# A change to a kernel

A Trainium2 kernel in raw Bass. Each change is traced through the code before it is run; then its result is given, and at the end why.

## The inputs

From the reference program:

~~~python
kernel_name = 'mk_xattn_ffn_d1_seqx_r4_282c24'
~~~

The reference program's inputs, by name, type and shape:

~~~text
x: float32 [32, 256, 256]
ctx_1024: float32 [32, 120, 256]
L0_xattn_Wq: float32 [256, 256]
L0_xattn_Wk: float32 [256, 256]
L0_xattn_Wv: float32 [256, 256]
L0_xattn_Wp: float32 [256, 256]
L0_xattn_bp: float32 [256]
L0_ffn_norm_weight: float32 [256]
L0_ffn_router_weight: float32 [16, 256]
L0_ffn_router_bias: float32 [16]
L0_ffn_fc1_weight: float32 [16, 1024, 256]
L0_ffn_fc1_bias: float32 [16, 1024]
L0_ffn_fc2_weight: float32 [16, 256, 1024]
L0_ffn_fc2_bias: float32 [16, 256]
~~~

## The kernel

This version passes the check below. Parts that the changes do not touch are left out, as marked.

~~~python
import concourse.bass as bass
from concourse import mybir
from contextlib import ExitStack
FP32 = mybir.dt.float32
FP32R = mybir.dt.float32r
BF16 = mybir.dt.bfloat16
FP16 = mybir.dt.float16
I32 = mybir.dt.int32
U32 = mybir.dt.uint32
ALU = mybir.AluOpType
ACT = mybir.ActivationFunctionType
AX = mybir.AxisListType
P = 128
B, S, D = 32, 256, 256
M = 120
H, DH = 16, 16
KD = D // P
TB = S // P
N = B * S
NT = N // P
E = 16
F = 1024
KF = F // P
CAP = N // E
NC = 8
CT = N // NC
TC = NT // NC
GT = CAP // P
GROUPS = ((0, 2), (2, 4), (4, 8), (8, 12), (12, 16))
SA, SB = 32, 16
EPS = 1e-5
SCALE = DH ** -0.5
HP = P // 2
HN, HALVES, HE = 4, 2, 2
MAX_ROW = 3
NQ = TB * HN
# ... lines 37 to 49 stand in the diff
        return [sb(f"{name}{u}", shape, dt) for u in range(2)]
    wq_sb, wk_sb, wv_sb, wp_sb = (sb(n, [P, KD, D], FP32) for n in ("wq_sb", "wk_sb", "wv_sb", "wp_sb"))
    bp_sb = sb("bp_sb", [P, D], FP32)
# ... lines 53 to 55 left out
    minus_half = sb("minus_half", [P, TB], FP32)
    warm = sb("warm", [P, 1], FP32)
    no_max = sb("no_max", [H, S], FP32)
    ones = sb("ones", [HALVES, H * M], FP32)
    X = pair("X", [P, TB, D], FP32)
# ... lines 61 to 68 left out
    QX = pair("QX", [P, HN * HE, S], FP32R)
    KX = pair("KX", [P, HN, HALVES, HE, M], FP32R)
    VA = pair("VA", [P, H, DH, 2], FP32)
    NM = pair("NM", [P, TB, H], FP32)
    NMT = sb("NMT", [H, S], FP32R)
    PT = pair("PT", [P, H, S], FP32)
    PVS = sb("PVS", [P, 2, 2 * S], FP32)
    OC, RC, RR = (sb(n, [P, KD, S], FP32) for n in ("OC", "RC", "RR"))
    OT = pair("OT", [P, KD, S], FP32)
    X1 = pair("X1", [P, TB, D], FP32)
    bn2, mv2, rstd2 = pair("bn2", [P, TB, 6], FP32), pair("mv2", [P, TB, 2], FP32), pair("rstd2", [P, TB], FP32)
# ... lines 80 to 87 stand in the diff
    key_bank = bank[6]
    query_bank, xn2_bank = bank[7], bank[7]
    wk_loaded, w_loaded = sem("wk_loaded"), sem("w_loaded")
# ... lines 91 to 93 left out
    xn2_stored = [sem(f"xn2_stored{u}") for u in range(2)]
# ... lines 95 to 109 left out
    score_done, exp_ready = sem("score_done"), sem("exp_ready")
    pv_done, pvs0_ready, pvs1_ready = sem("pv_done"), sem("pvs0_ready"), sem("pvs1_ready")
    rr_ready, oT_ready = sem("rr_ready"), sem("oT_ready")
    proj_done, x1_ready = sem("proj_done"), sem("x1_ready")
    stats2_a, stats2_ready = sem("stats2_a"), sem("stats2_ready")
    ve2_ready, rstd2_ready = sem("ve2_ready"), sem("rstd2_ready")
# ... lines 116 to 121 stand in the diff
            eng.wait_ge(s, value)
    def known(b):
        return isinstance(b, int)
    def batch(i, c, off):
        b, j = 2 * i + c - off, i + (c - off) // 2
        return b, (c - off) % 2, j, not known(b) or 0 <= b < B
    def run(eng, step, first, last):
        lo = last + 2 + (last + 2) % 2
        hi = (B + first) // 2 * 2
# ... lines 131 to 139 left out
    def _(sp):
# ... lines 141 to 150 left out
        sp.dma_start(bp_sb[:, :], bp.rearrange("(o d) -> o d", o=1).to_broadcast([P, D])).then_inc(w_loaded, 16)
        load_x(1, 1)
        load_ctx(1, 1)
        sp.dma_start(nw_sb[:, :], nw).then_inc(w_loaded, 16)
        sp.dma_start(rw_sb[:, :, :], rw.rearrange("(k p) e -> p k e", p=P)).then_inc(w_loaded, 16)
        sp.dma_start(rb_sb[:, :], rb.rearrange("(o d) -> o d", o=1).to_broadcast([P, E])).then_inc(w_loaded, 16)
# ... lines 157 to 161 left out
        def hold(s, value):
            wait(sp, s, value)
            if not known(value):
                sp.sem_inc(sp_passed, 1)
        def step(i, c):
# ... lines 167 to 180 left out
            def maxima():
                b, u, j, live = batch(i, c, -1)
                if live:
                    hold(nmT_ready, b + 1)
                    sp.dma_start(QX[u][MAX_ROW:P:HP, :, :].bitcast(FP32), NMT[:, :].bitcast(FP32)).then_inc(max_moved[u], 16)
            def clear_maxima():
                b, u, j, live = batch(i, c, -2)
                if live:
# ... lines 189 to 191 left out
                    sp.dma_start(QX[u][MAX_ROW:P:HP, :, :].bitcast(FP32), no_max[:, :]).then_inc(qx_moved[u], 16)
# ... lines 193 to 218 left out
            def store_x1():
                b, u, j, live = batch(i, c, 2)
                if live:
                    hold(x1_ready, b + 1)
                    sp.dma_start(out[bass.ds(b, 1), :, :].rearrange("o (t p) d -> p (o t) d", p=P),
                                 X1[u][:, :, :]).then_inc(x1_stored[u], 16)
            def store_xn2():
                b, u, j, live = batch(i, c, 4)
                if live:
                    hold(xn2_ready, b + 1)
                    sp.dma_start(xn_table.rearrange("(p t) d -> p t d", t=NT)[:, bass.ds(TB * b, TB), :],
                                 XN2[u][:, :, :]).then_inc(xn2_stored[u], 16)
# ... lines 231 to 245 left out
        for u in range(2):
            sp.wait_ge(x1_stored[u], 16 * (B // 2))
            sp.wait_ge(xn2_stored[u], 16 * (B // 2))
    @block.gpsimd
    def _(pool):
        pool.memset(ident[:, :], 0.0).then_inc(pool_const, 1)
# ... lines 252 to 260 left out
        def step(i, c):
            def deviations(off, mv, ve, rstd, scale, add, stats_ready, ve_ready, rstd_ready):
                b, u, j, live = batch(i, c, off)
                if live:
                    pool.wait_ge(stats_ready, b + 1)
                    pool.sem_inc(pool_passed, 1)
                    pool.tensor_scalar(ve[u][:, :], mv[u][:, :, 1], scale, add, ALU.mult, ALU.add).then_inc(ve_ready, 1)
# ... lines 268 to 275 left out
            def attended():
                b, u, j, live = batch(i, c, 1)
                if live:
                    pool.wait_ge(rr_ready, KD * (b + 1))
                    pool.wait_ge(oc_moved, 16 * (b + 1))
                    wait(pool, proj_done, b - 1)
                    pool.tensor_tensor(OT[u][:, :, :], OC[:, :, :], RR[:, :, :], ALU.mult).then_inc(oT_ready, 1)
            def rows1():
                b, u, j, live = batch(i, c, -2)
                if live:
                    wait(pool, xnT_done, b - 1)
                    pool.wait_ge(rstd1_ready, b + 1)
# ... lines 288 to 294 stand in the diff
                    normalise(X1[u], mv2[u], rstd2[u], XN2[u], xn2_ready)
            def residual():
                b, u, j, live = batch(i, c, -1)
                if live:
                    if known(b) and b == 0:
                        pool.wait_ge(w_loaded, 16 * 7)
                    wait(pool, x1_ready, b - 1)
                    pool.tensor_tensor(XB[u][:, :, :], X[u][:, :, :],
                                       bp_sb[:, :].rearrange("p (o d) -> p o d", o=1).to_broadcast([P, TB, D]),
                                       ALU.add).then_inc(xb_ready, 1)
# ... lines 305 to 311 left out
            deviations(1, mv2, ve2, rstd2, 1.0 + EPS, EPS * EPS, stats2_ready, ve2_ready, rstd2_ready)
        run(pool, step, -2, 2)
    @block.scalar
    def _(act):
        act.wait_ge(pool_const, NCONST)
        act.activation(warm[:, :], minus_half[:, 0:1], ACT.Exp)
        def step(i, c):
            def exp(k):
                b, u, j, live = batch(i, c, 0)
# ... lines 321 to 327 stand in the diff
                if live:
                    act.wait_ge(pv_done, HN * b + 2 * (half + 1))
                    wait(act, oc_moved, 16 * b)
                    wait(act, rc_moved, 16 * b)
                    act.activation(PVS[:, half, :], pv_bank[half][:, :], ACT.Copy).then_inc(ready, 1)
            def rows():
                b, u, j, live = batch(i, c, -2)
                if live:
                    act.wait_ge(xnT_done, b + 1)
                    wait(act, q_done, b - 1)
                    act.activation(XNT[u][:, :, :], xn_bank[:, :], ACT.Copy).then_inc(xnT_ready, 1)
            def maxima():
                b, u, j, live = batch(i, c, -1)
                if live:
# ... lines 342 to 345 left out
                    act.activation(NMT[:, :], max_bank[0:H, 0:S], ACT.Copy).then_inc(nmT_ready, 1)
            def queries():
                b, u, j, live = batch(i, c, -2)
                if live:
# ... lines 350 to 353 left out
                    act.activation(QH[:, :, :], query_bank[:, :], ACT.Copy).then_inc(qh_ready, 1)
            def values():
                b, u, j, live = batch(i, c, -1)
                if live:
                    act.wait_ge(v_done, b + 1)
                    wait(act, pv_done, HN * (b - 1))
                    act.activation(VA[u][0:M, :, :, 0], value_bank[0:M, 0:D], ACT.Copy).then_inc(va_ready, 1)
# ... lines 361 to 372 left out
            def rows2():
                b, u, j, live = batch(i, c, 3)
                if live:
                    act.wait_ge(xn2T_done, b + 1)
                    wait(act, logit_done, b - 1)
# ... lines 378 to 389 left out
            exp(5)
            keep_pv(0, pvs0_ready)
# ... lines 392 to 397 stand in the diff
            queries()
        run(act, step, -2, 3)
    @block.vector
    def _(dve):
        for u in range(2):
            dve.memset(QX[u][:, :, :].bitcast(FP32), 0.0).then_inc(dve_const, 1)
            dve.memset(KX[u][:, :, :, :, :].bitcast(FP32), 0.0).then_inc(dve_const, 1)
        dve.memset(KH[:, :, :, :].bitcast(FP32), 0.0).then_inc(dve_const, 1)
        dve.memset(KL[:, :, :, :].bitcast(FP32), 0.0).then_inc(dve_const, 1)
        def step(i, c):
# ... lines 408 to 415 left out
            def row_sums(g):
                b, u, j, live = batch(i, c, 0)
                if live:
                    if g == 0:
                        dve.wait_ge(rc_moved, 16 * (b + 1))
                        wait(dve, oT_ready, b)
                    dve.reciprocal(RR[:, g, :], RC[:, g, :]).then_inc(rr_ready, 1)
            def low_queries():
                b, u, j, live = batch(i, c, -2)
                if live:
# ... lines 426 to 429 left out
                    dve.tensor_tensor(QL[:, :, :], query_bank[:, :].rearrange("p (e q) -> p e q", q=S),
                                      QH[:, :, :].bitcast(FP32), ALU.subtract).then_inc(ql_ready, 1)
# ... lines 432 to 436 left out
            def keep_logits():
                b, u, j, live = batch(i, c, 4)
                if live:
                    dve.wait_ge(logit_done, b + 1)
                    dve.tensor_tensor(L[:, bass.ds(TB * b, TB), :],
                                      logit_bank[:, 0:TB * E].rearrange("p (t e) -> p t e", e=E),
                                      rb_sb[:, :].rearrange("p (o e) -> p o e", o=1).to_broadcast([P, TB, E]),
                                      ALU.add).then_inc(logit_ready, 1)
            def low_keys():
                b, u, j, live = batch(i, c, -3)
                if live:
# ... lines 448 to 451 left out
                    for f in range(HALVES):
                        own = slice(HP * f, HP * (f + 1))
# ... lines 454 to 456 left out
            def row_max(q):
                b, u, j, live = batch(i, c, -1)
                if live:
                    t, n = q // HN, q % HN
                    dve.wait_ge(smax_done, NQ * b + q + 1)
                    if q == 0:
                        wait(dve, nmT_done, b - 1)
                    dve.tensor_reduce(NM[u][:, t, :].rearrange("p (f n e) -> p n e f", n=HN, e=HE)[:, n, :, :],
                                      smax_bank[q % 2][:, 0:4 * M].rearrange("p (e f m) -> p e f m", f=HALVES, m=M),
                                      axis=AX.X, op=ALU.max, negate=True).then_inc(max_ready, 1)
            def residual():
                b, u, j, live = batch(i, c, 1)
                if live:
                    dve.wait_ge(proj_done, b + 1)
                    dve.wait_ge(xb_ready, b + 1)
                    wait(dve, x1_stored[u], 16 * j)
                    wait(dve, xn2_ready, b - 1)
                    dve.tensor_tensor(X1[u][:, :, :], proj_bank[:, :].rearrange("p (t d) -> p t d", d=D), XB[u][:, :, :],
# ... lines 475 to 489 stand in the diff
    @block.tensor
    def _(pe):
        pe.wait_ge(pool_const, 2)
        pe.wait_ge(wk_loaded, 16)
        def step(i, c):
            def transpose_rows(dst, src, done):
                for k in range(KD):
                    for t in range(TB):
                        ins = pe.transpose(dst[:, k * S + t * P:k * S + (t + 1) * P], src[:, t, k * P:(k + 1) * P],
                                           ident[:, :])
                ins.then_inc(done, 1)
            def keys():
                b, u, j, live = batch(i, c, -3)
                if live:
                    pe.wait_ge(ctx_loaded[u], 16 * (j + 1))
                    if known(b) and b < 3:
                        wait(pe, kl_ready, b)
# ... lines 507 to 513 left out
            def rows():
                b, u, j, live = batch(i, c, -2)
                if live:
                    pe.wait_ge(xn_ready, b + 1)
                    if known(b) and b < 2:
                        wait(pe, xnT_ready, b)
                    elif known(b) and b < 6:
                        pe.wait_ge(nmT_ready, b - 1)
                    else:
                        pe.wait_ge(logit_ready, b - 5)
                    transpose_rows(xn_bank, XN[u], xnT_done)
            def queries():
                b, u, j, live = batch(i, c, -2)
                if live:
# ... lines 528 to 530 left out
                    if known(b) and b < 5:
                        wait(pe, ql_ready, b)
# ... lines 533 to 539 left out
            def values():
                b, u, j, live = batch(i, c, -2)
                if live:
                    pe.wait_ge(ctx_loaded[u], 16 * (j + 1))
                    if known(b) and b < 2:
                        wait(pe, va_ready, b)
# ... lines 546 to 552 left out
            def max_scores(q):
                b, u, j, live = batch(i, c, -1)
                if live:
# ... lines 556 to 561 left out
                    wait(pe, max_ready, NQ * b + q - 1)
# ... lines 563 to 566 left out
            def maxima():
                b, u, j, live = batch(i, c, -1)
                if live:
                    pe.wait_ge(max_ready, NQ * (b + 1))
                    if known(b) and b + 1 >= B:
                        pe.wait_ge(logit_ready, b - 4)
                    else:
                        pe.wait_ge(xnT_ready, b + 2)
                    for t in range(TB):
                        ins = pe.transpose(max_bank[0:H, t * P:(t + 1) * P], NM[u][:, t, :], ident[:, :])
                    ins.then_inc(nmT_done, 1)
            def scores(n, off):
                b, u, j, live = batch(i, c, off)
# ... lines 580 to 590 stand in the diff
                b, u, j, live = batch(i, c, off)
                if live:
                    if k == 0:
                        if known(b) and b + 1 >= B:
# ... lines 595 to 603 left out
                    pe.wait_ge(exp_ready, H // HE * b + 2 * (k + 1))
# ... lines 605 to 622 left out
            def rows2():
                b, u, j, live = batch(i, c, 3)
                if live:
                    pe.wait_ge(xn2_ready, b + 1)
                    if known(b) and b + 4 >= B:
                        pe.wait_ge(ql_ready, B)
                        pe.wait_ge(xn2T_ready, b)
# ... lines 630 to 635 stand in the diff
                    pe.wait_ge(xn2T_ready, b + 1)
                    if known(b) and b + 4 >= B:
                        pe.wait_ge(nmT_ready, B)
                        pe.wait_ge(logit_ready, b)
                    else:
                        pe.wait_ge(nmT_ready, b + 5)
                    for t in range(TB):
                        for k in range(KD):
# ... lines 644 to 650 stand in the diff
            weigh(1, 0)
            max_scores(2)
            max_scores(3)
            scores(3, 0)
            weigh(2, 0)
            max_scores(4)
            max_scores(5)
            rows()
# ... lines 659 to 664 stand in the diff
            router_logits()
            keys()
            scores(0, -1)
            values()
# ... lines 669 to 674 stand in the diff
    n = 2
    for k in range(-(NC - 1), NC):
        pool.wait_ge(consts, n)
# ... lines 678 to 684 left out
def sum_experts(eng, tree, src, ready):
    for k, dst in enumerate(tree):
        w = E >> (k + 1)
        if k:
# ... lines 689 to 706 stand in the diff
    ones16 = sb("ones16", [P, P], FP16)
    spread = sb("spread", [P, E, NC, TC], FP16)
    ends = sb("ends", [P, E, NT], FP16)
    below = sb("below", [P, GT, 4, NT], FP16)
# ... lines 711 to 713 left out
    RI = pair("RI", [P, GT], I32)
    FR, first_place = pair("FR", [P, GT, P], FP32), pair("first_place", [P, GT], FP32)
    before = sb("before", [P, GT, P], FP16)
    picked2 = sb("picked2", [P, 2, GT, P], FP32)
    place = pair("place", [P, GT], FP32)
# ... lines 719 to 731 stand in the diff
    ranked2 = sb("ranked2", [P, 2, CT], FP32)
    cand, missed, both = (sb(n, [P, 1], U32) for n in ("cand", "missed", "both"))
    bit = [sb(f"bit{u}", [P, 1], U32) for u in range(2)]
# ... lines 735 to 739 left out
    HF = [hf4[:, n, :] for n in range(4)]
    RK = [rows2[:, u, :, :] for u in range(2)]
    picked = [picked2[:, u, :, :] for u in range(2)]
    prefix, chosen = ranked2[:, 0, :], ranked2[:, 1, :]
    first_rows = [ranked2[:, u, :].rearrange("p (r w) -> p r w", w=2 * P) for u in range(2)]
# ... lines 745 to 756 stand in the diff
    taken, gates = eq_count.rearrange("p (t e) -> p t e", e=E), gt_count.rearrange("p (j q) -> p j q", j=TC)
    expl = rows2[:, 0, :, :].rearrange("p r w -> p (r w)").rearrange("p (t e) -> p t e", e=E)
    tree_at = rows2[:, 1, :, :].rearrange("p r w -> p (r w)")
    tree, start = [], 0
    for k in range(4):
        w = NT * (E >> (k + 1))
        tree.append(tree_at[:, start:start + w].rearrange("p (t e) -> p t e", t=NT))
        start += w
    xt_bank = bank[0:2]
# ... lines 766 to 778 stand in the diff
    w1_loaded, w2_loaded, c_loaded = sem("w1_loaded"), sem("w2_loaded"), sem("c_loaded")
    w1h_ready, w1l_ready, w2h_ready, w2l_ready = (sem(n) for n in ("w1h_ready", "w1l_ready", "w2h_ready", "w2l_ready"))
# ... lines 781 to 799 left out
    def _(sp):
# ... lines 801 to 808 left out
        def load_b(e, u, first=False):
            if not first:
                sp.wait_ge(y0_ready, e)
            sp.dma_start(B2[u][:, :], b2[bass.ds(e, 1), :].to_broadcast([P, D])).then_inc(b2_loaded[u], 16)
        sp.dma_start(W1[:, :, :], w1T[0:1, :, :].rearrange("o (k p) f -> p (o k) f", p=P)).then_inc(w1_loaded, 16)
        sp.dma_start(W2[:, :, :], w2T[0:1, :, :].rearrange("o (k p) d -> p (o k) d", p=P)).then_inc(w2_loaded, 16)
        sp.dma_start(NW[:, :], nw).then_inc(c_loaded, 16)
        sp.dma_start(B1[:, :], b1).then_inc(c_loaded, 16)
# ... lines 817 to 826 left out
        for e in (2, 0, 1, 3):
            sp.dma_start(slot_table.rearrange("(e c j) w -> e c (j w)", e=E, c=NC)[e], rows[e:P:E, :]).then_inc(early_stored, 16)
# ... lines 829 to 846 left out
    def _(pool):
        def lookup(dst, table, rows, done, gs=range(GT)):
            for g in gs:
                pool.indirect_dma_start(out=dst[:, g, :], out_offset=None, in_=table,
                                        in_offset=bass.IndirectOffsetOnAxis(ap=rows[:, g:g + 1], axis=0)).then_inc(done, 16)
# ... lines 852 to 862 left out
        def add_up(i, u, first):
# ... lines 864 to 868 left out
            for g in range(GT):
                pool.indirect_dma_start(out=out, in_=C[u][:, g, :], in_offset=None, compute_op=ALU.add,
                                        out_offset=bass.IndirectOffsetOnAxis(ap=IO[u][:, g:g + 1], axis=0)) \
                    .then_inc(added, 16)
        pool.tensor_scalar(minus_half_e[:, :], same_e16[:, :], -0.5, 0.0, ALU.mult, ALU.add).then_inc(weights_ready, 1)
        pool.iota(s_col[:, :], pattern=[[1, GT]], base=0, channel_multiplier=GT,
                  allow_small_or_imprecise_dtypes=True).then_inc(rank_consts, 1)
        pool.iota(first_row[:, :, :], pattern=[[0, 1], [NT, E]], base=0, channel_multiplier=0,
                  allow_small_or_imprecise_dtypes=True).then_inc(rank_consts, 1)
        pool.iota(p_row[:, :], pattern=[[1, P]], base=0, channel_multiplier=0,
# ... lines 879 to 885 stand in the diff
        pool.wait_ge(w1h_ready, 2)
        pool.tensor_tensor(W1L[:, :, :], W1[:, :, :], W1H[:, :, :].bitcast(FP32), ALU.subtract).then_inc(w1l_ready, 2)
        pool.wait_ge(w2h_ready, 1)
        pool.tensor_tensor(W2L[:, :, :], W2[:, :, :], W2H[:, :, :].bitcast(FP32), ALU.subtract).then_inc(w2l_ready, 1)
        pool.wait_ge(w1h_ready, 4)
        for k in range(KD):
            pool.tensor_tensor(W1_1[:, 1, k, :, :], W1[:, k, :].rearrange("p (f c) -> p f c", c=P),
                               W1_1[:, 0, k, :, :].bitcast(FP32), ALU.subtract).then_inc(w1l_ready, 1)
        pool.wait_ge(rsm_ready, 1)
        pool.tensor_tensor(probs[:, :, :], expl, rsm[:, :, :].to_broadcast([P, NT, E]), ALU.mult).then_inc(probs_ready, 1)
        pool.wait_ge(first_stored, 16 * FE)
        pool.wait_ge(row_ready, 1)
        def landed(done, count):
            pool.wait_ge(done, 16 * GT * count)
# ... lines 900 to 947 left out
        for g in range(GT):
# ... lines 949 to 951 left out
            pool.indirect_dma_start(out=out, in_=C[1][:, g, :], in_offset=None, compute_op=ALU.add,
                                    out_offset=bass.IndirectOffsetOnAxis(ap=IO[1][:, g:g + 1], axis=0)).then_inc(added, 16)
        pool.wait_ge(added, 16 * GT * E)
    @block.vector
    def _(dve):
        n = [0]
        def then(ins):
            n[0] += 1
            ins.then_inc(step_dve, 1)
# ... lines 961 to 967 stand in the diff
                .then_inc(bit_ready, 1)
            dve.wait_ge(bit_ready, ROUNDS * turn + (r + 2))
            dve.tensor_scalar(both[:, :], cand[:, :], bit[(r + 1) % 2][:, :], None, ALU.bitwise_xor).then_inc(step_dve, 1)
            dve.wait_ge(total_done, ROUNDS * turn + (r + 2))
            dve.tensor_scalar(missed[:, :], cnt_bank[:, 0:1], GMAX if alone else SMAX, bit[r % 2][:, :], ALU.is_lt, ALU.mult) \
                .then_inc(step_dve, 1)
# ... lines 974 to 994 stand in the diff
        dve.wait_ge(bit_ready, 1)
        then(dve.tensor_scalar(cand[:, :], cand_i[:, :].bitcast(U32), bit[0][:, :], None, ALU.bitwise_xor))
        assert n[0] == BASE
# ... lines 998 to 1007 left out
        dve.tensor_scalar(gt, LT, thr, None, ALU.is_gt, ALU.add, accum_out=counts[:, 0:1]).then_inc(step_dve, 1)
        dve.tensor_scalar(eq, LT, thr, None, ALU.is_equal, ALU.add, accum_out=counts[:, 1:2]).then_inc(step_dve, 1)
        n[0] += 2
        dve.wait_ge(step_dve, n[0])
# ... lines 1012 to 1015 left out
        dve.tensor_scalar(need[:, 4:5], need[:, 2:3], need[:, 0:1], float(CAP), ALU.subtract, ALU.add).then_inc(need_ready, 1)
# ... lines 1017 to 1020 left out
        def spread_of(lo, hi):
            dve.tensor_tensor(spread[:, lo:hi, :, :],
                              ident[:, :].rearrange("p (c e o) -> p e c o", e=E, o=1)[:, lo:hi, :, :].to_broadcast([P, hi - lo, NC, TC]),
                              prefix[:, P - 1:CT:P].rearrange("p (a b j) -> p a b j", a=1, b=1).to_broadcast([P, hi - lo, NC, TC]),
                              ALU.mult).then_inc(spread_ready, 1)
        def ends_of(lo, hi, src):
            dve.tensor_copy(ends[:, lo:hi, :], src.rearrange("p (e t) -> p e t", t=NT)).then_inc(ends_ready, 1)
        def tiles(g):
            lo, hi = GROUPS[g]
# ... lines 1030 to 1040 left out
            dve.tensor_copy(row_of[:, lo:hi, :], row_f[:, lo:hi, :]).then_inc(row_ready, 1)
        def gate_values():
# ... lines 1043 to 1050 left out
            dve.tensor_reduce(gate_total[:, :, 0], taken, axis=AX.X, op=ALU.add).then_inc(gate_step, 1)
            dve.wait_ge(gate_step, 2)
            dve.tensor_scalar(no_gate[:, :, :], gate_total[:, :, :], 0.0, None, ALU.is_equal).then_inc(gate_step, 1)
            dve.wait_ge(gate_step, 3)
            dve.tensor_tensor(gate_sum[:, :, :], gate_total[:, :, :], no_gate[:, :, :], ALU.add).then_inc(gate_step, 1)
            dve.wait_ge(gate_step, 4)
            dve.reciprocal(gate_scale[:, :, :], gate_sum[:, :, :]).then_inc(gate_step, 1)
            dve.wait_ge(gate_step, 5)
            dve.tensor_tensor(gates.rearrange("p j (c e) -> p c j e", e=E), probs[:, :, :].rearrange("p (c j) e -> p c j e", j=TC),
                              gate_scale[:, :, :].rearrange("p (c j) o -> p c j o", j=TC).to_broadcast([P, NC, TC, E]),
                              ALU.mult).then_inc(gates_ready, 1)
        def next_rows(e, u):
            dve.tensor_copy(RI[u][:, :], row_of[:, bass.ds(e + 2, 1), :].rearrange("p o r -> p (o r)")).then_inc(ri_ready, 1)
        def numbers(e, u, at):
            tile = tile_of[:, bass.ds(e, 1), :].rearrange("p o r -> p (o r)")
            dve.scalar_tensor_tensor(II[u][:, :], at[u][:, :], float(NT), tile, ALU.mult, ALU.add)
            dve.scalar_tensor_tensor(out_row[:, bass.ds(e, 1), :].rearrange("p o r -> p (o r)"), tile, float(P), at[u][:, :],
                                     ALU.mult, ALU.add).then_inc(idx_ready, 1)
        def count(u, src, at, rs):
# ... lines 1070 to 1106 left out
        def split_1(e, half):
# ... lines 1108 to 1110 left out
            dve.tensor_tensor(W1L[:, :, fs], W1[:, :, fs], W1H[:, :, fs].bitcast(FP32), ALU.subtract).then_inc(w1l_ready, 1)
        def split_2(e):
            dve.wait_ge(w2h_ready, e + 1)
            dve.wait_ge(y_done, e)
            dve.tensor_tensor(W2L[:, :, :], W2[:, :, :], W2H[:, :, :].bitcast(FP32), ALU.subtract).then_inc(w2l_ready, 1)
        def columns(i, u):
# ... lines 1117 to 1244 left out
        for g in range(GT):
            dve.wait_ge(last_done, g + 1)
            dve.tensor_tensor(Y0[:, g, :], last_bank[g][:, 0:D], B2[1][:, :], ALU.add).then_inc(last_ready, 1)
            dve.wait_ge(last_ready, g + 1)
            dve.tensor_scalar(C[1][:, g, :], Y0[:, g, :], GK[1][:, g:g + 1], None, ALU.mult).then_inc(last_c, 1)
    @block.scalar
    def _(act):
        def split_1(e, half):
# ... lines 1253 to 1255 left out
            act.activation(W1H[:, :, fs], W1[:, :, fs], ACT.Copy).then_inc(w1h_ready, 1)
        def split_2(e):
            act.wait_ge(w2_loaded, 16 * (e + 1))
            act.wait_ge(y_done, e)
            act.activation(W2H[:, :, :], W2[:, :, :], ACT.Copy).then_inc(w2h_ready, 1)
# ... lines 1261 to 1266 left out
        def high(i, u, f):
            e = 2 * i + u
            act.wait_ge(hf_ready, KF * e + (f + 1))
            act.activation(HH[u][:, f, :], HF[f % 4], ACT.Copy).then_inc(hh_ready, 1)
# ... lines 1271 to 1279 left out
        act.wait_ge(lx_ready, 1)
        act.activation(expl, expl, ACT.Exp).then_inc(ex_ready, 1)
        def signs(r):
            act.wait_ge(step_dve, BASE + 3 * r)
# ... lines 1284 to 1343 left out
            if f and f != 2:
                high(E // 2 - 1, 1, f - 1)
# ... lines 1346 to 1355 stand in the diff
            if not alone:
                pe.wait_ge(signs_ready, ROUNDS * turn + (r - ALONE))
                ins = pe.matmul(cnt_bank[:, 0:1], minus_half_e[:, :], sign16[:, :], start=False, stop=True)
# ... lines 1359 to 1368 left out
        pe.matmul(cnt_bank[:, 2:4], same_e_below[:, :], counts[:, :], start=True, stop=True).then_inc(total_done, 1)
        def columns(i, u, first=False):
# ... lines 1371 to 1418 left out
        def keep_clock(times):
            for _ in range(times):
                pe.matmul(first_ends_bank[:, :], ones16[:, :], spread[:, 8:16, :, :].rearrange("p e c j -> p (e c j)"), start=True, stop=True)
# ... lines 1422 to 1467 left out
def program(nc, x, ctxT, wq, wk, wv, wp, bp, nw, rw, rb, w1T, b1, w2T, b2, out):
    xn_table = nc.dram_tensor("xn_table", [N, D], FP32, kind="Internal").ap()
    slot_table = nc.dram_tensor("slot_table", [E * NT, 2 * P], FP32, kind="Internal").ap()
    first_ranks = nc.dram_tensor("first_ranks", [FE * NT, P], FP32, kind="Internal").ap()
    with ExitStack() as ctx:
        def sem(name):
            return ctx.enter_context(nc.semaphore(name))
        bank = [ctx.enter_context(nc.psum_tensor(f"bank{n}", [P, 512], FP32)) for n in range(8)]
        ident = ctx.enter_context(nc.sbuf_tensor("ident", [P, P], FP32))
        L = ctx.enter_context(nc.sbuf_tensor("L", [P, NT, E], FP32))
# ... lines 1478 to 1487 stand in the diff
    import concourse.bacc as bacc
    from concourse.bass_utils import run_bass_kernel_spmd
    t = np.ascontiguousarray
    def by_head(w):
        return t(np.reshape(np.transpose(np.reshape(w, (D, HN, HALVES, HE, DH)), (0, 3, 2, 4, 1)), (D, D)))
    laid = {
        "x": t(inputs["x"]),
        "ctxT": t(np.transpose(inputs["ctx_1024"], (0, 2, 1))),
        "wq": by_head(inputs["L0_xattn_Wq"]), "wk": by_head(inputs["L0_xattn_Wk"]),
# ... lines 1497 to 1513 left out
~~~

## The check

Each version is built for the chip and then run in the instruction-level simulator with its race detector on. The run must end, and the outputs must be finite and agree with the reference within bounds. A version can fail by a data race, a semaphore race, a deadlock, NaN or inf, wrong values, a read of memory that it has not written, or a refusal by the build. The simulator fills memory that was never written with NaN and refuses most reads of bytes that still belong to an earlier tile.

## Change 1, to the kernel above

~~~diff
--- before.py
+++ after.py
@@ -37,13 +37,19 @@
 NCONST = 7
 GMAX = float(CAP) - 0.5
 ROUNDS = 8
+CLOCK = (8, 24, 20)
 ALONE = 2
 HT = CT // 2
 SMAX = GMAX - NC * HT / 2
-BASE = 7
+BASE = 3
 FIRST_W1, FIRST_W2, SECOND_W1 = 3, 8, 20
 FE = 2
-def attention_phase(nc, ctx, sem, bank, ident, L, search_consts, x, ctxT, wq, wk, wv, wp, bp, nw, rw, rb, out, xn_table):
+def search_views(tiles):
+    hf4, XG = tiles[0], tiles[1:3]
+    logits, columns = (hf4[:, 2 * v:2 * (v + 1), :].rearrange("p n s -> p (n s)") for v in range(2))
+    halves = [XG[u][:, :, :].rearrange("p g d -> p (g d)")[:, HT * v:HT * (v + 1)] for u in range(2) for v in range(2)]
+    return logits, columns, halves[0], halves[1], halves[2:4]
+def attention_phase(nc, ctx, sem, bank, ident, L, search_tiles, search_consts, x, ctxT, wq, wk, wv, wp, bp, nw, rw, rb, out, xn_table):
     def sb(name, shape, dt):
         return ctx.enter_context(nc.sbuf_tensor(name, shape, dt))
     def pair(name, shape, dt):
@@ -80,8 +86,13 @@
     ve2 = pair("ve2", [P, TB], FP32)
     XN2 = pair("XN2", [P, TB, D], FP32)
     XN2T = pair("XN2T", [P, KD, S], FP32)
+    LT, LPF, odd, _, (not_sign, even) = search_views(search_tiles)
+    LP, mx = LPF.rearrange("p (j q) -> p j q", j=TC), search_tiles[3]
+    EARLY = TC - TB
     smax_bank = bank[0:2]
-    score_bank = bank[2:4]
+    logits_t = bank[0:2]
+    def score_bank(b, n):
+        return bank[0:2] if known(b) and b == B - 1 and n % 2 else bank[2:4]
     pv_bank = [bank[4], bank[6]]
     value_bank, proj_bank = bank[4], bank[4]
     xn_bank, max_bank, logit_bank = bank[5], bank[5], bank[5]
@@ -116,6 +127,7 @@
     xn2_ready = sem("xn2_ready")
     xn2T_done, xn2T_ready = sem("xn2T_done"), sem("xn2T_ready")
     logit_done, logit_ready = sem("logit_done"), sem("logit_ready")
+    lp_ready, lt_done, lt_ready, mx_ready, odd_ready = (sem(n) for n in ("lp_ready", "lt_done", "lt_ready", "mx_ready", "odd_ready"))
     pool_passed, dve_passed, sp_passed = sem("pool_passed"), sem("dve_passed"), sem("sp_passed")
     def wait(eng, s, value):
         if not isinstance(value, int) or value > 0:
@@ -288,7 +300,7 @@
                     normalise(X[u], mv1[u], rstd1[u], XN[u], xn_ready)
             def rows2():
                 b, u, j, live = batch(i, c, 2)
-                if live:
+                if live and not (known(b) and b == B - 1):
                     wait(pool, xn2T_done, b - 1)
                     wait(pool, xn2_stored[u], 16 * j)
                     pool.wait_ge(rstd2_ready, b + 1)
@@ -321,7 +333,7 @@
                 if live:
                     act.wait_ge(score_done, HN * b + k // 2 + 1)
                     wait(act, pv_done, HN * (b - 2) + k // 2 + 1)
-                    act.activation(PT[u][0:M, HE * k:HE * (k + 1), :], score_bank[k % 2][0:M, :], ACT.Exp, scale=SCALE) \
+                    act.activation(PT[u][0:M, HE * k:HE * (k + 1), :], score_bank(b, k // 2)[k % 2][0:M, :], ACT.Exp, scale=SCALE) \
                         .then_inc(exp_ready, 1)
             def keep_pv(half, ready):
                 b, u, j, live = batch(i, c, 0)
@@ -392,6 +404,10 @@
             exp(6)
             exp(7)
             rows2()
+            if known(i) and 2 * i + c == B + 2:
+                act.wait_ge(lt_done, 1)
+                act.activation(LT[:, 0:P * 4], logits_t[0][:, :], ACT.Copy).then_inc(lt_ready, 1)
+                act.activation(LT[:, P * 4:P * EARLY], logits_t[1][:, 0:P * (EARLY - 4)], ACT.Copy).then_inc(lt_ready, 1)
             keep_pv(1, pvs1_ready)
             rows()
             maxima()
@@ -475,15 +491,54 @@
                                       ALU.add).then_inc(x1_ready, 1)
                     dve.wait_ge(x1_ready, b + 1)
                     statistics(X1[u], bn2[u], mv2[u], TB * (b + 1), stats2_a, stats2_ready)
+            def last_rows():
+                u, j = (B - 1) % 2, (B - 1) // 2
+                dve.wait_ge(rstd2_ready, B)
+                dve.wait_ge(xn2_ready, B - 1)
+                dve.wait_ge(xn2T_done, B - 2)
+                dve.wait_ge(xn2_stored[u], 16 * j)
+                for t in range(TB):
+                    ins = dve.tensor_scalar(XN2[u][:, t, :], X1[u][:, t, :], mv2[u][:, t, 0:1], rstd2[u][:, t:t + 1],
+                                            ALU.subtract, ALU.mult)
+                ins.then_inc(xn2_ready, 1)
+            def turn_logits(batches, lo, hi):
+                dve.wait_ge(logit_ready, batches)
+                dve.tensor_copy(LP[:, lo:hi, :].rearrange("p j (c e) -> p j c e", e=E),
+                                L[:, :, :].rearrange("p (c j) e -> p j c e", j=TC)[:, lo:hi, :, :]).then_inc(lp_ready, 1)
+            def row_maxima(lo, hi):
+                dve.tensor_reduce(mx[:, lo:hi, 0], L[:, lo:hi, :], axis=AX.X, op=ALU.max).then_inc(mx_ready, 1)
+            def odd_logits():
+                x = LT[:, 0:HT].bitcast(U32)
+                dve.wait_ge(lt_ready, 1)
+                dve.tensor_scalar(not_sign.bitcast(U32), x, 31, 1, ALU.logical_shift_right, ALU.bitwise_xor).then_inc(odd_ready, 1)
+                dve.tensor_scalar(even.bitcast(U32), x, 1, 1, ALU.logical_shift_right, ALU.logical_shift_left).then_inc(odd_ready, 1)
+                dve.wait_ge(odd_ready, 2)
+                dve.tensor_tensor(odd.bitcast(U32), even.bitcast(U32), not_sign.bitcast(U32), ALU.bitwise_or).then_inc(odd_ready, 1)
+            last = 2 * i + c - (B - 1) if known(i) else -B
+            if last == 2:
+                last_rows()
             for q in range(4):
                 row_max(q)
+            if last == 4:
+                odd_logits()
             keep_logits()
+            if last == 3:
+                turn_logits(B - 1, 0, EARLY)
+                row_maxima(0, TB * (B - 1))
+            if last == 4:
+                turn_logits(B, EARLY, TC)
+                row_maxima(TB * (B - 1), TB * B)
+                dve.wait_ge(lt_done, 2)
+                dve.tensor_copy(LT[:, P * EARLY:CT], logits_t[1][:, P * (EARLY - 4):P * 4]).then_inc(lt_ready, 1)
             for q in range(4, NQ):
                 row_max(q)
-            residual()
+            if last != 0:
+                residual()
             row_sums(0)
             low_queries()
             row_sums(1)
+            if last == 0:
+                residual()
             rows()
             low_keys()
         run(dve, step, -3, 4)
@@ -580,11 +635,11 @@
                 if live:
                     if n == 0:
                         pe.wait_ge(max_moved[u], 16 * (j + 1))
-                    wait(pe, exp_ready, H // HE * b + 2 * n)
+                    wait(pe, exp_ready, H // HE * b + 2 * (n - (n > 0 and known(b) and b == B - 1)))
                     for e in range(HE):
                         for f in range(HALVES):
                             own = slice(HP * f, HP * (f + 1))
-                            ins = pe.matmul(score_bank[f][0:M, e * S:(e + 1) * S], KX[u][own, n, f, e, :],
+                            ins = pe.matmul(score_bank(b, n)[f][0:M, e * S:(e + 1) * S], KX[u][own, n, f, e, :],
                                             QX[u][own, HE * n + e, :], start=True, stop=True)
                     ins.then_inc(score_done, 1)
             def weigh(k, off):
@@ -630,6 +685,14 @@
                     else:
                         pe.wait_ge(ql_ready, b + 5)
                     transpose_rows(xn2_bank, XN2[u], xn2T_done)
+            def turn_logits(count, lo, hi):
+                pe.wait_ge(lp_ready, count)
+                for j in range(lo, hi):
+                    ins = pe.transpose(logits_t[j // 4][:, P * (j % 4):P * (j % 4 + 1)], LP[:, j, :], ident[:, :])
+                ins.then_inc(lt_done, 1)
+            def keep_clock(times):
+                for _ in range(times):
+                    pe.matmul(bank[3][:, 0:HALVES * M], QX[0][:, 0, 0:P], KX[0][:, 0, :, 0, :], start=True, stop=True)
             def router_logits():
                 b, u, j, live = batch(i, c, 3)
                 if live:
@@ -644,7 +707,12 @@
                             ins = pe.matmul(logit_bank[:, t * E:(t + 1) * E], XN2T[u][:, k, t * P:(t + 1) * P], rw_sb[:, k, :],
                                             start=k == 0, stop=k == KD - 1)
                     ins.then_inc(logit_done, 1)
+            last = 2 * i + c - (B - 1) if known(i) else -B
+            if last == 3:
+                keep_clock(CLOCK[2])
             rows2()
+            if last == 3:
+                turn_logits(1, 0, EARLY)
             max_scores(0)
             scores(2, 0)
             max_scores(1)
@@ -659,6 +727,10 @@
             weigh(3, 0)
             max_scores(6)
             max_scores(7)
+            if last == 0:
+                keep_clock(CLOCK[0])
+            if last == 1:
+                keep_clock(CLOCK[1])
             project()
             maxima()
             queries()
@@ -669,6 +741,10 @@
             scores(1, -1)
             weigh(0, -1)
         run(pe, step, -3, 3)
+        pe.wait_ge(lp_ready, 2)
+        for j in range(EARLY, TC):
+            ins = pe.transpose(logits_t[j // 4][:, P * (j % 4):P * (j % 4 + 1)], LP[:, j, :], ident[:, :])
+        ins.then_inc(lt_done, 1)
 def search_constants(pool, consts, same_e, same_e_below, same_e16, zero_row):
     pool.memset(same_e[:, :], 0.0).then_inc(consts, 1)
     pool.memset(zero_row[:, :], 0.0).then_inc(consts, 1)
@@ -689,18 +765,19 @@
             eng.wait_ge(ready, k)
         eng.tensor_tensor(dst[:, :, :], src[:, :, 0:w], src[:, :, w:2 * w], ALU.add).then_inc(ready, 1)
         src = dst
-def routed_phase(nc, ctx, sem, bank, ident, L, search_consts, slot_table, first_ranks, xn_table, w1T, b1, w2T, b2, nw, out):
+def routed_phase(nc, ctx, sem, bank, ident, L, search_tiles, search_consts, slot_table, first_ranks, xn_table, w1T, b1, w2T, b2, nw, out):
     def sb(name, shape, dt):
         return ctx.enter_context(nc.sbuf_tensor(name, shape, dt))
     def pair(name, shape, dt):
         return [sb(f"{name}{u}", shape, dt) for u in range(2)]
+    hf4, XG, gate_total = search_tiles[0], search_tiles[1:3], search_tiles[3]
+    LT, LP, odd, sign_of, _ = search_views(search_tiles)
     same_e, same_e_below, same_e16, zero_row = search_consts
     probs = sb("probs", [P, NT, E], FP32)
     W1, W2 = sb("W1", [P, KD, F], FP32), sb("W2", [P, KF, D], FP32)
     W1H, W1L = sb("W1H", [P, KD, F], FP32R), sb("W1L", [P, KD, F], FP32R)
     W2H, W2L = sb("W2H", [P, KF, D], FP32R), sb("W2L", [P, KF, D], FP32R)
     B1, NW = sb("B1", [P, E * KF], FP32), sb("NW", [P, KD], FP32)
-    XG = pair("XG", [P, GT, D], FP32)
     p_row = sb("p_row", [P, P], FP32)
     s_col = sb("s_col", [P, GT], FP32)
     first_row = sb("first_row", [P, 1, E], FP32)
@@ -719,13 +796,11 @@
     G = pair("G", [P, GT], FP32)
     all_gates = sb("all_gates", [P, E, GT], FP32)
     out_row = sb("out_row", [P, E, GT], I32)
-    gate_total, no_gate, gate_sum, gate_scale = (sb(n, [P, NT, 1], FP32) for n in
-                                                 ("gate_total", "no_gate", "gate_sum", "gate_scale"))
+    no_gate, gate_sum, gate_scale = (sb(n, [P, NT, 1], FP32) for n in ("no_gate", "gate_sum", "gate_scale"))
     B2 = pair("B2", [P, D], FP32)
     II, IO = pair("II", [P, GT], I32), pair("IO", [P, GT], I32)
     GK = pair("GK", [P, GT], FP32)
     XTH, XTL = pair("XTH", [P, KD, CAP], FP32R), pair("XTL", [P, KD, CAP], FP32R)
-    hf4 = sb("hf4", [P, 4, CAP], FP32)
     HH, HL = pair("HH", [P, KF, CAP], FP32R), pair("HL", [P, KF, CAP], FP32R)
     Y0 = sb("Y0", [P, GT, D], FP32)
     C = pair("C", [P, GT, D], FP32)
@@ -745,12 +820,8 @@
     table_rows = W1[:, :, :].rearrange("p k f -> p (k f)").rearrange("p (j s q) -> p j s q", s=2, q=P)
     W1_1 = HH[1][:, :, :].rearrange("p f (s k c) -> p s k f c", s=2, k=KD)
     minus_half_e = sb("minus_half_e", [P, P], FP16)
-    odd, sign_of, not_sign, even = (XG[u][:, :, :].rearrange("p g d -> p (g d)")[:, HT * v:HT * (v + 1)]
-                                    for u in range(2) for v in range(2))
     mx, rsm = gate_total, no_gate
-    LT = hf4[:, 0:2, :].rearrange("p n s -> p (n s)")
-    junk = hf4[:, 2:4, :].rearrange("p n s -> p (n s)")
-    LP = junk.rearrange("p (j q) -> p j q", j=TC)
+    junk = LP
     eq = Y0[:, :, :].rearrange("p g d -> p (g d)")
     gt = picked2[:, :, :, :].rearrange("p u r q -> p (u r q)")
     eq_count, gt_count = (C[u][:, :, :].rearrange("p g d -> p (g d)") for u in range(2))
@@ -766,13 +837,12 @@
     h_bank = bank[2:6]
     y_bank = bank[6:8]
     last_bank = [bank[0], bank[1], bank[6], bank[7]]
-    logits_t, cnt_bank, first_ends_bank = bank[0:2], bank[2], bank[3]
+    cnt_bank, first_ends_bank = bank[2], bank[3]
     ends_bank, taken_bank, gates_bank = bank[4:6], bank[6:8], bank[6:8]
-    lp_ready, lt_done = sem("lp_ready"), sem("lt_done")
     step_dve, bit_ready = sem("step_dve"), sem("bit_ready")
     count_ready, total_done = sem("count_ready"), sem("total_done")
     signs_ready, weights_ready = sem("signs_ready"), sem("weights_ready")
-    mx_ready, lx_ready, ex_ready = sem("mx_ready"), sem("lx_ready"), sem("ex_ready")
+    lx_ready, ex_ready = sem("lx_ready"), sem("ex_ready")
     sum_ready, rsm_ready, probs_ready = sem("sum_ready"), sem("rsm_ready"), sem("probs_ready")
     need_ready, prefix_ready, chosen_ready = sem("need_ready"), sem("prefix_ready"), sem("chosen_ready")
     first_stored, early_stored, slot_stored = sem("first_stored"), sem("early_stored"), sem("slot_stored")
@@ -879,7 +949,6 @@
                   allow_small_or_imprecise_dtypes=True).then_inc(rank_consts, 1)
         pool.memset(row_of[:, E:E + 2, :], 0).then_inc(rank_consts, 1)
         pool.memset(ones16[:, :], 1.0).then_inc(rank_consts, 1)
-        pool.wait_ge(mx_ready, 1)
         pool.tensor_tensor(expl, L[:, :, :], mx[:, :, :].to_broadcast([P, NT, E]), ALU.subtract).then_inc(lx_ready, 1)
         pool.wait_ge(ex_ready, 1)
         sum_experts(pool, tree, expl, sum_ready)
@@ -961,7 +1030,7 @@
             dve.wait_ge(step_dve, n[0])
         def decide(turn, r, alone=False):
             m = 3 * ROUNDS * turn + (BASE + 3 * r)
-            own = slice(0, CT if alone else HT)
+            own = slice(0 if alone else HT, CT)
             dve.tensor_scalar(junk[:, own], LT[:, own], cand[:, :].bitcast(FP32), None, ALU.is_ge, ALU.add,
                               accum_out=count16[:, :]).then_inc(count_ready, 1)
             dve.tensor_scalar(bit[(r + 1) % 2][:, :], bit[r % 2][:, :], 1, None, ALU.logical_shift_right) \
@@ -974,21 +1043,8 @@
             dve.wait_ge(step_dve, m + 2)
             dve.tensor_scalar(cand[:, :], both[:, :], missed[:, :], None, ALU.bitwise_xor).then_inc(step_dve, 1)
             dve.wait_ge(step_dve, m + 3)
-        dve.tensor_copy(LP.rearrange("p j (c e) -> p j c e", e=E),
-                        L[:, :, :].rearrange("p (c j) e -> p j c e", j=TC)).then_inc(lp_ready, 1)
-        dve.tensor_reduce(mx[:, :, 0], L[:, :, :], axis=AX.X, op=ALU.max).then_inc(mx_ready, 1)
-        dve.wait_ge(lt_done, 1)
-        for j in range(2):
-            ins = dve.tensor_copy(LT[:, 512 * j:512 * (j + 1)], logits_t[j][:, :])
-        then(ins)
         dve.tensor_scalar(junk, LT, 0.0, None, ALU.is_ge, ALU.add, accum_out=count16[:, :]).then_inc(count_ready, 1)
         dve.memset(bit[0][:, :], 1 << 30).then_inc(bit_ready, 1)
-        dve.tensor_scalar(not_sign.bitcast(U32), LT[:, HT:CT].bitcast(U32), 31, 1, ALU.logical_shift_right, ALU.bitwise_xor).then_inc(step_dve, 1)
-        dve.tensor_scalar(even.bitcast(U32), LT[:, HT:CT].bitcast(U32), 1, 1, ALU.logical_shift_right, ALU.logical_shift_left).then_inc(step_dve, 1)
-        n[0] += 2
-        dve.wait_ge(step_dve, n[0])
-        dve.tensor_tensor(odd.bitcast(U32), even.bitcast(U32), not_sign.bitcast(U32), ALU.bitwise_or).then_inc(step_dve, 1)
-        n[0] += 1
         dve.wait_ge(total_done, 1)
         then(dve.tensor_scalar(missed_i[:, :], cnt_bank[:, 0:1], GMAX, None, ALU.is_lt))
         then(dve.tensor_scalar(cand_i[:, :], missed_i[:, :], 31, 31, ALU.logical_shift_left, ALU.arith_shift_right))
@@ -1346,10 +1402,6 @@
         high(E // 2 - 1, 1, KF - 1)
     @block.tensor
     def _(pe):
-        pe.wait_ge(lp_ready, 1)
-        for j in range(TC):
-            ins = pe.transpose(logits_t[j // 4][:, P * (j % 4):P * (j % 4 + 1)], LP[:, j, :], ident[:, :])
-        ins.then_inc(lt_done, 1)
         def total(turn, r, alone=False):
             pe.wait_ge(count_ready, ROUNDS * turn + (r + 1))
             ins = pe.matmul(cnt_bank[:, 0:1], same_e16[:, :], count16[:, :], start=True, stop=alone)
@@ -1478,10 +1530,12 @@
         search_consts = [ctx.enter_context(nc.sbuf_tensor(name, shape, dt)) for name, shape, dt in
                          (("same_e", [P, P], FP32), ("same_e_below", [P, P], FP32), ("same_e16", [P, P], FP16),
                           ("zero_row", [P, CT], FP32))]
+        search_tiles = [ctx.enter_context(nc.sbuf_tensor(name, shape, FP32)) for name, shape in
+                        (("hf4", [P, 4, CAP]), ("XG0", [P, GT, D]), ("XG1", [P, GT, D]), ("gate_total", [P, NT, 1]))]
         with ExitStack() as phase:
-            attention_phase(nc, phase, sem, bank, ident, L, search_consts, x, ctxT, wq, wk, wv, wp, bp, nw, rw, rb, out, xn_table)
+            attention_phase(nc, phase, sem, bank, ident, L, search_tiles, search_consts, x, ctxT, wq, wk, wv, wp, bp, nw, rw, rb, out, xn_table)
         with ExitStack() as phase:
-            routed_phase(nc, phase, sem, bank, ident, L, search_consts, slot_table, first_ranks, xn_table, w1T, b1, w2T, b2,
+            routed_phase(nc, phase, sem, bank, ident, L, search_tiles, search_consts, slot_table, first_ranks, xn_table, w1T, b1, w2T, b2,
                          nw, out.rearrange("b s d -> (b s) d"))
 def kernel(**inputs):
     import numpy as np
~~~

### Trace

1. Hunks in order.
- Constants: `CLOCK`, `BASE = 3`, `search_views` over hf4, XG0, XG1.
- Attention head: LT, LP, odd, not_sign, even, mx as views; `logits_t = bank[0:2]`; `score_bank(b, n)` is bank[0:2] for b = 31 with odd n. Five semaphores.
- GpSimd `rows2` drops b = 31.
- ScalarE `exp` takes its bank from `score_bank`; at step 34 it adds two copies of logits_t to LT.
- VectorE adds `last_rows`, `turn_logits`, `row_maxima`, `odd_logits`; `residual` moves at last = 0.
- TensorE: changed `exp_ready` wait; `turn_logits`, `keep_clock` on bank[3], final transposes.
- Routed phase: shared tiles, old transposition and odd computation removed, `own` swapped to HT:CT, `mx_ready` wait removed.
- Program: four tiles allocated outside both phases.

2. Static range. For TensorE and VectorE `hi` = (32-3)//2*2 = 28; for ScalarE and GpSimd it is 30. With t = 2i + c, `last` = t - 31, so last 0 to 4 is t = 31 to 35, all known steps. A symbolic i gives `last = -B`, and no special branch fires. ScalarE's final step is 31 + 3 = 34, which contains `B + 2`; VectorE's is 35. Every special branch is reached once.

3. Views. CAP = 512, CT = 1024, HT = 512, TC = 8, GT = 4. hf4 yields LT and LP of 1024 each; each XG yields two halves of 512. `halves[0], halves[1], halves[2:4]` gives odd, sign_of, (not_sign, even), the old order. EARLY = 6. LP[j, c] takes tile 8c + j; the highest tile with j at most 5 is 61, of batch 30. `turn_logits(B - 1, 0, EARLY)` waits for 31 batches, exactly enough. Columns j = 6, 7 wait for 32. `mx` is filled 0:62, then 62:64.

4. Do the odd score groups of b = 31 overwrite bank[0:2] while `row_max` reads? `scores(1, -1)` for b = 31 runs at t = 30. Earlier in that TensorE step `maxima()` has `pe.wait_ge(max_ready, NQ * (b + 1))` with b = 31, so all eight reductions have finished. That line closes it.

5. The reduced wait. For b = 31, n = 0 waits 248: bank[2:4] is free after batch 30. n = 1 waits 248. n = 2 waits 250: exps 0 and 1 have read bank[2:4]. n = 3 waits 252: exps 2 and 3 have read bank[0:2]. ScalarE's `score_bank(b, k // 2)[k % 2]` uses the same n. These agree.

6. `keep_clock` writes bank[3] columns 0:240. At t = 31 it follows `weigh(3, 0)`, whose `exp_ready` wait is 248 + 8, so exp has left bank[3]. The output has 128 columns of QX as partitions and 2 x 120 moving elements, within one bank; both operands are FP32R. Its operands QX[0], KX[0] belong to batch 30. No batch 32 is live to rewrite them, and `scores` waited `max_moved` for 30. Later calls meet no other user of bank[3].

7. `last_rows` at t = 33: `rstd2_ready` 32, `xn2_ready` 31, `xn2T_done` 30 and `xn2_stored[1]` 16*15. XN2[1] was last used by batch 29: transposition count 30, stored as the fifteenth odd batch. These protect the overwrite. Its increment makes `xn2_ready` 32 only after GpSimd's 31, so the count is not ambiguous. Only the second t increments; VectorE's queue is strict FIFO, though a reader needs the semaphore, and TensorE waits for 32. X1 and mv2 precede `rstd2_ready`.

8. Does moving `residual` at t = 31 deadlock? It handles b = 30 after `row_sums` of b = 31. Those need `oT_ready` 31 and `rc_moved` 16*32. `attended` of b = 30 needs `rr_ready` 62, already made at t = 30. The moved sums of 31 need `weigh(3, 0)`, which TensorE issues before `project` of b = 30; that weighing therefore cannot depend on residual 30. GpSimd's `deviations(1, ...)` for b = 30 is last in its step. SP's x1 store at t = 31 needs only `x1_ready` 30. Part of `weigh` is left out, but no printed cycle appears.

9. Tail. VectorE t = 34 keeps batch 30 and gives `lp_ready` 1. TensorE t = 34 does `rows2`, transposes j 0 to 5, then `router_logits`. ScalarE does `rows2` of 31, waits `lt_done` 1, and copies 512 and 256 columns. VectorE t = 35 waits `lt_ready` 1, makes odd from LT[0:512], keeps batch 31, raises `lp_ready` 2. TensorE transposes j 6, 7; VectorE waits `lt_done` 2 and copies the rest. No cycle. bank[0:2] was free since `weigh(3, 0)` at t = 31. LP columns being read and written are disjoint.

10. Bank 1: is ScalarE's second copy, columns 0:256, ordered before TensorE's writes to columns 256:512? TensorE waits only `lp_ready` 2; VectorE's path to it observed `lt_ready` 1, the first copy. No semaphore proves that the second copy ended. The bytes are disjoint, but the Trainium skill's PSUM page says different engines on one bank and quadrant collide if simultaneous. In time, the second copy follows the first directly, about (172+256)/1.2 = 357 ns. VectorE must meanwhile run three 512-element operations, the logits of batch 31 and the LP copy before TensorE may start. The odd `tensor_tensor` alone takes about (512+151)/0.96 = 690 ns by the skill's VectorE page. A simultaneous access is therefore not expected, yet by semaphores alone the pair stays open: a failure only if the detector orders whole banks.

11. Routed phase. `then` now runs three times before the assert: missed_i, cand_i, cand, matching BASE = 3. odd covers 0:512, and `own` for joint rounds is 512:1024, so every logit is counted once. The `alone` rounds still take 0:1024. `junk` is flat columns, the form its uses need.

12. Who orders LT, odd and mx between phases? The removed `mx_ready` wait leaves GpSimd reading mx with no printed semaphore, and no wait takes `odd_ready` 3. The routed phase is a separate block. The kernel above already loads W1 by DMA at its start into memory given back by the attention phase, with no printed wait for the last attention readers. Its correctness needs a join at the block's end, which covers these reads too.

13. Space grows in attention by 8192 + 8192 + 256 bytes per partition. Its total cannot be formed, since declarations are left out. The large printed ones (PT 32 KiB, QX 16, KX 15, the weights 8, `ones` 7.5 and pairs of 4, among others) stay well below the limit. The routed total is unchanged.

14. Weighing: counts, banks and views agree, and no cycle was found. The riskiest new access is TensorE's j 6, 7 write to bank 1 beside ScalarE's copy; disjoint columns and the long VectorE chain before `lp_ready` 2 keep it apart in time, though not by a semaphore. The next is the odd scores in bank[0:2], closed by the `max_ready` wait in `maxima`. The forecast is a pass, with a bank conflict as the main alternative.

Verdict before the run: it passes the check (chance of passing: 66 in 100).

### Result

The version failed with a data race.

~~~text
PsumBankConflict: PSUM bank conflict (core 0): PE WRITE(bank1) and the earlier Activation READ(bank1) both use PSUM bank 1, partitions 0-31, and nothing orders them: the earlier instruction is Activation instruction #579 and engine PE is only synchronized with Activation instructions through #578.
Prior Instruction I-1543 : ACT Activation out=[dt.float32@hf4_set+512:[[2048, 128], [1, 256]]] in=[dt.float32@bank1_set:[[512, 128], [1, 256]], 0, 1, 0] func=ActivationFunctionType.Copy  update:S[lt_ready]++1
Current Instruction I-3774 :  PE Matmult wait:S[lp_ready]>=2 out=[dt.float32@bank1_set+256:[[512, 128], [1, 128]]] in=[dt.float32@ident_set:[[128, 128], [1, 128]], dt.float32@hf4_set+1792:[[2048, 128], [1, 128]]] start_tensor_calc=True stop_tensor_calc=True is_transpose=True tile_size=(128, 128) tile_position=(0, 0) 
~~~

## Trying a fix

Step 10 found this pair: Activation #579 is the second `logits_t[1]` copy, and I-3774 writes bank1+256 behind `lp_ready` 2 alone. Synchronization through #578 is the first copy, `lt_ready` 1. TensorE must see `lt_ready` 2 before its final transposes.

~~~diff
--- before.py
+++ after.py
@@ -743,4 +743,5 @@
         run(pe, step, -3, 3)
         pe.wait_ge(lp_ready, 2)
+        pe.wait_ge(lt_ready, 2)
         for j in range(EARLY, TC):
             ins = pe.transpose(logits_t[j // 4][:, P * (j % 4):P * (j % 4 + 1)], LP[:, j, :], ident[:, :])
~~~

Both ScalarE copies need only `lt_done` 1, so they end without the final transposes and no cycle arises. The third `lt_ready` increment follows `lt_done` 2, hence the new wait, so the count stays unambiguous. VectorE's last bank read is then ordered after both copies too. Space is unchanged. The remaining risk is a later fault hidden by this one, chiefly at the phase boundary or in left-out lines. Chance of passing: 85 in 100.

The patched version passed the check.

The patched version passed, which confirms that no second fault hid behind the first for this check; it was not run on a chip. The patch cures the fault: TensorE now waits for both ScalarE copies. It gives up only the chance that the j = 6, 7 transposes start beside the second copy. Those transposes write bank 1 and that copy reads it, so that overlap was the fault itself.

## Why change 1 failed

The rule comes from the message and from the Trainium skill's PSUM page: order accesses of different engines by bank and quadrant, not by address. Before the change, one `lt_done` increment followed all eight transposes and VectorE alone then copied the banks, so no read stood between two sets of writes.

On a chip (not run), the PSUM page says simultaneous access raises `PSUM_COLLISION` and spoils data; likely the long VectorE chain separates the two.

The trace in hindsight. Step 10 went wrong in its weighing. It named the pair and the gap: "No semaphore proves that the second copy ended." It then discounted the gap on estimated durations, about 357 ns against 690 ns, and made failure depend on whether "the detector orders whole banks". Step 14 repeated this and forecast a pass.

Those durations follow the cited formulas, but a duration is not an ordering. The page that step 10 cited already put the hazard at the bank and quadrant, so disjoint columns gave no protection.

Step 9's "No cycle" holds. Step 12's phase boundary and step 13's space were no faults: the patched version keeps both and passes.

To carry over. When two engines access the same PSUM bank and quadrant, check that semaphore waits order the accesses, directly or through other engines, even where the columns are disjoint. Here one engine reads a bank between two sets of TensorE writes, so the second set must be ordered after the last of those reads, and in this kernel the awaited `lt_ready` count must include that read's increment. An estimated time gap does not replace that wait.
